# A change to a kernel

A Trainium2 kernel in Tile for eight cores. Each change is traced through the code before it is run; then its result is given, and at the end why.

## The inputs

From the reference program:

~~~python
kernel_name = 'mk_adj_preln_d2_adj_128_8f1b4a'
~~~

The reference program's inputs, by name, type and shape, before any split over the cores:

~~~text
x: bfloat16 [16, 1024, 128]
adj: bfloat16 [1024, 1024]
L0_gnn_weight: bfloat16 [128, 128]
L0_gnn_bias: bfloat16 [128]
L1_gnn_w3_w: bfloat16 [128, 256]
L1_gnn_w3_b: bfloat16 [128]
L1_gnn_u3_w: bfloat16 [128, 128]
L1_gnn_u3_b: bfloat16 [128]
L1_gnn_w4_w: bfloat16 [128, 256]
L1_gnn_w4_b: bfloat16 [128]
L1_gnn_w5_w: bfloat16 [128, 256]
L1_gnn_w5_b: bfloat16 [128]
L1_gnn_u5_w: bfloat16 [128, 128]
L1_gnn_u5_b: bfloat16 [128]
~~~

## The kernel

This version passes the check below.

~~~python
from contextlib import ExitStack
from concourse import bass, mybir
from concourse.libnrt import ArmIdentity
from concourse.masks import make_identity
from concourse.kernels.custom_comms.operand import get_peer_info
BF = mybir.dt.bfloat16
F16 = mybir.dt.float16
F32 = mybir.dt.float32
ENG = mybir.EngineType
ACT = mybir.ActivationFunctionType
ALU = mybir.AluOpType
EPS = 1e-5
N, D, NB, NT, NH = 1024, 128, 2, 8, 2
HN = N // NH
STEPS = 5
CORES = 8
ARMS = 128
def input_shard_spec():
    return {"x": (("core_a", "core_b", "hbm"), None, None)}
def kernel(tc, ins, outs):
    nc = tc.nc
    x, adj, out = ins["x"][:, :, :], ins["adj"][:, :], outs[0][:, :, :]
    with ExitStack() as es:
        cst = es.enter_context(tc.tile_pool(name="cst", bufs=1))
        wk = es.enter_context(tc.tile_pool(name="wk", bufs=3))
        ps = es.enter_context(tc.tile_pool(name="ps", bufs=1, space=bass.MemoryType.PSUM))
        ident = cst.tile([128, 128], BF, name="ident")
        make_identity(nc, ident[:])
        identh = cst.tile([128, 128], F16, name="identh")
        nc.gpsimd.tensor_copy(identh[:], ident[:])
        eps = cst.tile([128, 1], F32, name="eps")
        warm = cst.tile([128, 1], F32, name="warm")
        nc.vector.memset(eps[:], EPS)
        nc.scalar.activation(out=warm[:], in_=eps[:], func=ACT.Sqrt)
        xs = [cst.tile([128, NT, D], BF, name=f"xs{b}") for b in range(NB)]
        adjn = [cst.tile([128, N], BF, name=f"adjn{t}") for t in range(NT)]
        adj_v = adj.rearrange("(p t) m -> p t m", t=NT)
        x_v = x.rearrange("b (p t) d -> b p t d", t=NT)
        w0 = cst.tile([128, D], BF, name="w0")
        w3 = cst.tile([128, 2 * D], BF, name="w3")
        w4 = cst.tile([128, 2 * D], BF, name="w4")
        w5 = cst.tile([128, 2 * D], BF, name="w5")
        u3 = cst.tile([128, D], BF, name="u3")
        u5 = cst.tile([128, D], BF, name="u5")
        b0 = cst.tile([128, D], BF, name="b0")
        bias = cst.tile([128, 5], BF, name="bias")
        nc.sync.dma_start(out=xs[0][:, 0:4], in_=x_v[0, :, 0:4])
        nc.sync.dma_start(out=xs[0][:, 4:8], in_=x_v[0, :, 4:8])
        nc.sync.dma_start(out=xs[1][:], in_=x_v[1])
        for t in range(NT):
            nc.sync.dma_start(out=adjn[t][:], in_=adj_v[:, t, :])
        nc.scalar.dma_start(out=b0[:], in_=ins["L0_gnn_bias"][:].rearrange("(a d) -> a d", a=1).broadcast_to([128, D]))
        nc.scalar.dma_start(out=w0[:], in_=ins["L0_gnn_weight"][:, :])
        for t, n in ((w4, "L1_gnn_w4_w"), (w3, "L1_gnn_w3_w"), (w5, "L1_gnn_w5_w"),
                     (u3, "L1_gnn_u3_w"), (u5, "L1_gnn_u5_w")):
            nc.sync.dma_start(out=t[:], in_=ins[n][:, :])
        for i, n in enumerate(("w3_b", "w4_b", "w5_b", "u3_b", "u5_b")):
            nc.sync.dma_start(out=bias[:, i:i + 1], in_=ins["L1_gnn_" + n][:].rearrange("(d a) -> d a", a=1))
        adjT = [cst.tile([128, NT, HN], BF, name=f"adjT{hf}") for hf in range(NH)]
        h0 = [cst.tile([128, NT, D], F16, name=f"h0{b}") for b in range(NB)]
        xb = cst.tile([128, NT, NB, D], F32, name="xb")
        x1 = cst.tile([128, NT, NB, D], F32, name="x1")
        hN = [[[cst.tile([128, 4, D], F16, name=f"hN{i}{b}{hf}") for hf in range(NH)] for b in range(NB)] for i in range(2)]
        hT = [[cst.tile([128, HN], F16, name=f"hT{b}{hf}") for hf in range(NH)] for b in range(NB)]
        class LN:
            def __init__(self, n, src, dst):
                self.n, self.src, self.dst = n, src, dst
                self.st = wk.tile([128, n, 6], F32, name=f"st{n}")
                self.mv = wk.tile([128, n, 2], F32, name=f"mv{n}")
                self.sd = wk.tile([128, n], F32, name=f"sd{n}")
                self.rs = wk.tile([128, n], F32, name=f"rs{n}")
                self.nm = wk.tile([128, n], F32, name=f"nm{n}")
            def stats(self, it):
                for i in it:
                    nc.vector.bn_stats(out=self.st[:, i, :], in_=self.src(i))
                for i in it:
                    nc.vector.bn_aggr(out=self.mv[:, i, :], in_=self.st[:, i, :])
            def sqrt(self):
                nc.scalar.activation(out=self.sd[:], in_=self.mv[:, :, 1], func=ACT.Sqrt, bias=eps[:])
            def coef(self):
                nc.vector.reciprocal(self.rs[:], self.sd[:])
                nc.vector.scalar_tensor_tensor(out=self.nm[:], in0=self.mv[:, :, 0], scalar=-1.0, in1=self.rs[:],
                                               op0=ALU.mult, op1=ALU.mult)
            def norm_act(self, it):
                for i in it:
                    nc.scalar.activation(out=self.dst(i), in_=self.src(i), func=ACT.Relu, bias=self.nm[:, i:i + 1],
                                         scale=self.rs[:, i:i + 1])
            def norm_ts(self, eng, it):
                for i in it:
                    eng.tensor_scalar(self.dst(i), self.src(i), self.rs[:, i:i + 1], self.nm[:, i:i + 1], op0=ALU.mult, op1=ALU.add)
        tp, mp, gp, mt, ln2 = {}, {}, {}, {}, {}
        def adj_t(tn):
            v = adjn[tn][:].rearrange("p (q t) -> p t q", t=NT)
            tp[tn] = ps.tile([128, NT, 128], BF, name=f"tp{tn}", tag=f"T{tn % 2}")
            for j in range(NT):
                nc.tensor.transpose(tp[tn][:, j], v[:, j], ident[:])
        def aT(tn):
            return adjT[tn // 4][:, :, (tn % 4) * 128:(tn % 4 + 1) * 128]
        def mm(b, tn):
            if tn not in mp:
                mp[tn] = ps.tile([128, NB, 128], F32, name=f"mp{tn}", tag=("M0", "M1", "C0", "C1")[tn % 4])
            for k in range(NT):
                nc.tensor.matmul(mp[tn][:, b], lhsT=h0[b][:, k], rhs=aT(tn)[:, k], start=(k == 0), stop=(k == NT - 1))
        def mcopy(tn):
            mt[tn] = wk.tile([128, NB, 128], BF, name="mT0")
            nc.scalar.copy(mt[tn][:], mp[tn][:])
        def w0_mm(tn):
            gp[tn] = ps.tile([128, NB, D], F32, name=f"gp{tn}", tag=f"G{tn % 2}")
            for b in range(NB):
                nc.tensor.matmul(gp[tn][:, b], lhsT=mt[tn][:, b], rhs=w0[:], start=True, stop=True)
        def x1_add(tn):
            nc.vector.tensor_add(x1[:, tn], gp[tn][:], xb[:, tn])
            ln2[tn] = LN(NB, lambda b: x1[:, tn, b], lambda b: hN[0][b][tn // 4][:, tn % 4])
            ln2[tn].stats(range(NB))
        def xb_add(b, hf):
            nc.gpsimd.tensor_add(xb[:, hf * 4:hf * 4 + 4, b], xs[b][:, hf * 4:hf * 4 + 4],
                                 b0[:].rearrange("p (a d) -> p a d", a=1).broadcast_to([128, 4, D]))
        w3s = cst.tile([128, D], F32, name="w3s")
        w4s = cst.tile([128, D], F32, name="w4s")
        wb = cst.tile([128, 3, D], F16, name="wb")
        bz = cst.tile([128, 3], F32, name="bz")
        def weights_pool():
            nc.gpsimd.tensor_add(w3s[:], w3[:, 0:D], w3[:, D:2 * D])
            nc.gpsimd.tensor_add(w4s[:], w4[:, 0:D], w4[:, D:2 * D])
            nc.gpsimd.tensor_copy(wb[:, 0], w4s[:])
            nc.gpsimd.tensor_sub(wb[:, 1], w3s[:], w4s[:])
            nc.gpsimd.tensor_add(wb[:, 2], w5[:, 0:D], w5[:, D:2 * D])
            nc.gpsimd.tensor_add(bz[:, 0:1], bias[:, 0:1], bias[:, 3:4])
            nc.gpsimd.tensor_add(bz[:, 1:2], bias[:, 1:2], bias[:, 3:4])
            nc.gpsimd.tensor_add(bz[:, 2:3], bias[:, 2:3], bias[:, 4:5])
        with tc.manual_schedule(engines={ENG.PE, ENG.DVE, ENG.Activation, ENG.Pool}):
            wp = ps.tile([128, 128], F32, name="wp", tag="C1")
            for j in range(24):
                nc.tensor.matmul(wp[:], lhsT=ident[:], rhs=ident[:], start=True, stop=True)
            la = LN(NT, lambda i: xs[0][:, i], lambda i: h0[0][:, i])
            lb = LN(NT, lambda i: xs[1][:, i], lambda i: h0[1][:, i])
            la.stats(range(0, 4))
            la.stats(range(4, 8))
            adj_t(0)
            la.sqrt()
            lb.stats((0, 1))
            la.coef()
            la.norm_ts(nc.gpsimd, (6, 7))
            la.norm_ts(nc.vector, (3, 4, 5))
            la.norm_act((0, 1, 2))
            lb.stats((2, ))
            nc.vector.tensor_scalar_max(h0[0][:, 3:8], h0[0][:, 3:8], 0.0)
            adj_t(1)
            nc.scalar.copy(aT(0), tp[0][:])
            mm(0, 0)
            lb.stats(range(3, 8))
            xb_add(0, 0)
            xb_add(1, 0)
            lb.sqrt()
            nc.vector.tensor_copy(aT(1), tp[1][:])
            adj_t(2)
            mm(0, 1)
            lb.coef()
            lb.norm_ts(nc.gpsimd, (6, 7))
            lb.norm_ts(nc.vector, (3, 4, 5))
            lb.norm_act((0, 1, 2))
            adj_t(3)
            nc.vector.tensor_copy(aT(2), tp[2][:])
            nc.vector.tensor_scalar_max(h0[1][:, 3:8], h0[1][:, 3:8], 0.0)
            nc.scalar.copy(aT(3), tp[3][:])
            mm(0, 2)
            xb_add(0, 1)
            xb_add(1, 1)
            weights_pool()
            for i in range(NT + 1):
                if i < NT:
                    if i >= 4:
                        mm(0, i)
                    mm(1, i)
                    if i == 0:
                        mm(0, 3)
                if i < NT:
                    mcopy(i)
                if i < 4:
                    adj_t(i + 4)
                    if i == 1:
                        nc.scalar.copy(aT(i + 4), tp[i + 4][:])
                    else:
                        nc.vector.tensor_copy(aT(i + 4), tp[i + 4][:])
                if 2 <= i <= NT:
                    ln2[i - 2].sqrt()
                if i >= 3:
                    ln2[i - 3].norm_act(range(NB))
                if 1 <= i <= NT:
                    w0_mm(i - 1)
                    x1_add(i - 1)
                if i == NT:
                    ln2[i - 1].sqrt()
                if 2 <= i <= NT:
                    ln2[i - 2].coef()
                if i == NT:
                    ln2[i - 1].coef()
                    for j in (i - 2, i - 1):
                        ln2[j].norm_act((0, ))
                        ln2[j].norm_ts(nc.vector, (1, ))
                        nc.vector.tensor_scalar_max(ln2[j].dst(1), ln2[j].dst(1), 0.0)
                if i == 5:
                    ph = ps.tile([128, 3, 128], F16, name="wph", tag="T0")
                    pb = ps.tile([128, 2, 128], BF, name="wpb", tag="T1")
                    for j in range(3):
                        nc.tensor.transpose(ph[:, j], wb[:, j], identh[:])
                    for j, u in enumerate((u3, u5)):
                        nc.tensor.transpose(pb[:, j], u[:], ident[:])
                    wh = cst.tile([128, 3, 128], F16, name="wh")
                    ub = cst.tile([128, 2, 128], BF, name="ub")
                    nc.scalar.copy(wh[:], ph[:])
                    nc.scalar.copy(ub[:], pb[:])
        wT = {"w4": wh[:, 0], "wd": wh[:, 1], "w5": wh[:, 2], "u3": ub[:, 0], "u5": ub[:, 1]}
        for hf in range(NH):
            for b in range(NB):
                p = ps.tile([128, 4, 128], F16, name="T", tag=f"T{b}")
                for j in range(4):
                    nc.tensor.transpose(p[:, j], hN[0][b][hf][:, j], identh[:])
                nc.vector.tensor_copy(hT[b][hf][:], p[:].rearrange("p a b -> p (a b)"))
        def unit(s, b, hf, lo, w, tiles):
            sl = slice(lo, lo + w)
            nt = w // 128
            M, G, C = (t[:, sl] for t in tiles[:3])
            hn = hN[s % 2][b]
            for t in range(NT):
                nc.tensor.matmul(M, lhsT=hn[t // 4][:, t % 4, :], rhs=adjT[hf][:, t, sl], start=(t == 0), stop=(t == NT - 1))
            mT = wk.tile([128, w], BF, name=f"mT{w}")
            nc.vector.tensor_copy(mT[:], M)
            h = hT[b][hf][:, sl]
            nc.tensor.matmul(G, lhsT=wT["u3"], rhs=h, start=True, stop=False)
            nc.tensor.matmul(G, lhsT=wT["w4"], rhs=mT[:], start=False, stop=True)
            r = wk.tile([128, w], F16, name=f"r{w}")
            nc.scalar.activation(out=r[:], in_=G, func=ACT.Sigmoid, bias=bz[:, 1:2])
            rh = wk.tile([128, w], F16, name=f"rh{w}")
            nc.vector.tensor_mul(rh[:], r[:], h)
            nc.tensor.matmul(G, lhsT=wT["wd"], rhs=mT[:], start=False, stop=True, skip_group_check=True)
            z = wk.tile([128, w], F16, name=f"z{w}")
            nc.scalar.activation(out=z[:], in_=G, func=ACT.Sigmoid, bias=bz[:, 0:1])
            nc.tensor.matmul(C, lhsT=wT["w5"], rhs=mT[:], start=True, stop=False)
            nc.tensor.matmul(C, lhsT=wT["u5"], rhs=rh[:], start=False, stop=True)
            hv = wk.tile([128, w], F16, name=f"hv{w}")
            df = wk.tile([128, w], F16, name=f"df{w}")
            if s == STEPS - 1 and b == NB - 1:
                nc.vector.tensor_mul(df[:], z[:], h)
                nc.vector.tensor_sub(df[:], h, df[:])
                nc.scalar.activation(out=hv[:], in_=C, func=ACT.Tanh, bias=bz[:, 2:3])
                nc.vector.tensor_mul(hv[:], z[:], hv[:])
                for j in range(nt):
                    js = slice(j * 128, (j + 1) * 128)
                    o = tiles[3][:, lo + j * 128:lo + (j + 1) * 128]
                    nc.tensor.matmul(o, lhsT=df[:, js], rhs=identh[:], start=True, stop=False)
                    nc.tensor.matmul(o, lhsT=hv[:, js], rhs=identh[:], start=False, stop=True)
            else:
                nc.scalar.activation(out=hv[:], in_=C, func=ACT.Tanh, bias=bz[:, 2:3])
                nc.vector.tensor_sub(df[:], hv[:], h)
                nc.vector.tensor_mul(df[:], df[:], z[:])
                nc.vector.tensor_add(h, df[:], h)
                for j in range(nt):
                    nc.tensor.transpose(tiles[3][:, lo + j * 128:lo + (j + 1) * 128], h[:, j * 128:(j + 1) * 128], identh[:])
            hnew = tiles[3][:, sl].rearrange("p (t d) -> p t d", d=D)
            if s < STEPS - 1:
                nc.vector.tensor_copy(hN[(s + 1) % 2][b][hf][:, lo // 128:lo // 128 + nt], hnew)
            else:
                res = cst.tile([128, w], BF, name=f"res{b}{hf}{lo}")
                t0 = hf * 4 + lo // 128
                nc.vector.tensor_add(res[:].rearrange("p (t d) -> p t d", d=D), hnew, x1[:, t0:t0 + nt, b])
                pieces.append((b, hf * HN + lo, w, res))
        pieces = []
        for s in range(STEPS):
            for b in range(NB):
                for hf in range(NH):
                    last = s == STEPS - 1 and b == NB - 1
                    tags = "MGM" if s == 0 and b == 0 else "CGC" if s == 0 else "MGC"
                    tiles = [ps.tile([128, HN], F32, name=n, tag=f"{g}{hf}") for n, g in zip("MGC", tags)]
                    tiles.append(ps.tile([128, HN], F32 if last else F16, name="Tl" if last else "T", tag=f"T{hf}"))
                    for lo, w in (((0, 256), (256, 256)) if last and hf else ((0, HN), )):
                        unit(s, b, hf, lo, w, tiles)
        pa_of = {}
        for k in range(ARMS):
            a = ArmIdentity(k, n=ARMS)
            pa_of[a.logical] = a.pa
        every = [cst.tile([128, CORES, p[2]], BF, name=f"every{i}") for i, p in enumerate(pieces)]
        out_v = out.rearrange("(r b) (p t) d -> b p r (t d)", b=NB, t=NT)
        with tc.collective(replica_groups=[list(range(CORES))], sems=len(pieces), shared_outs=[e[:] for e in every]) as cc:
            for i, (b, lo, w, res) in enumerate(pieces):
                for arm in tc.SwitchCoreId([ENG.Pool, ENG.SP], n=ARMS):
                    rank = arm.logical % CORES
                    root = pa_of[arm.logical - rank]
                    if rank:
                        peer = get_peer_info(arm.pa, root)
                        cc.remote_dma(every[i][:, rank, :], res[:], remote_sem=cc.sems[i], pid=peer.peer_pid,
                                      routing_id=peer.peer_routing_id, dma_engine_mask=peer.peer_dma_mask)
                    else:
                        if i == 0:
                            cc.wait_entry_barrier(synchronizes=[])
                        total = sum(bin(get_peer_info(pa_of[arm.logical + k], root).peer_dma_mask).count("1")
                                    for k in range(1, CORES))
                        cc.wait_inc(cc.sems[i], total, acquire=[every[i][:]])
                        nc.sync.dma_start(out=out_v[b, :, 0, lo:lo + w], in_=res[:])
                        nc.sync.dma_start(out=out_v[b, :, 1:, lo:lo + w], in_=every[i][:, 1:, :])
~~~

## The check

Each version is built for the chip and then run in the instruction-level simulator with its race detector on. The run must end, and the outputs must be finite and agree with the reference within bounds. A version can fail by a data race, a semaphore race, a deadlock, NaN or inf, wrong values, a read of memory that it has not written, or a refusal by the build. The simulator fills memory that was never written with NaN and refuses most reads of bytes that still belong to an earlier tile. Tile gives a tile its slot at its first write; tiles of one tag take their slots in the order in which the code first writes them, while other ready work may be reordered; a deadlock over slots is found when the kernel is built. The race detector takes semaphore waits and drains, with what follows from them, as order. Queue order serves between TensorE's matmuls and transposes, except in the row-tile case below; on another engine it does not order a compute instruction's write after an earlier compute instruction's read, whatever the distance. It also counts as data races, when nothing orders them, two engines on one PSUM bank and 32-partition quadrant, reads included; two matmuls from different row tiles of one tiling mode into one bank and quadrant; and two Pool instructions in which different Q7 cores both read or both write the same 16 partitions, the cores being counted from each operand's start partition. A wait on an engine's compute instruction covers its earlier compute instructions. Most reads of SBUF or PSUM bytes last written under another tensor's name are refused, padding included.

## Change 1, to the kernel above

~~~diff
--- before.py
+++ after.py
@@ -91,7 +91,7 @@
         tp, mp, gp, mt, ln2 = {}, {}, {}, {}, {}
         def adj_t(tn):
             v = adjn[tn][:].rearrange("p (q t) -> p t q", t=NT)
-            tp[tn] = ps.tile([128, NT, 128], BF, name=f"tp{tn}", tag=f"T{tn % 2}")
+            tp[tn] = ps.tile([128, NT, 128], BF, name=f"tp{tn}", tag=("T0", "T1", "G0", "G1")[tn % 4])
             for j in range(NT):
                 nc.tensor.transpose(tp[tn][:, j], v[:, j], ident[:])
         def aT(tn):
@@ -140,30 +140,34 @@
             la.sqrt()
             lb.stats((0, 1))
             la.coef()
-            la.norm_ts(nc.gpsimd, (6, 7))
-            la.norm_ts(nc.vector, (3, 4, 5))
+            la.norm_ts(nc.gpsimd, (5, 6, 7))
+            la.norm_ts(nc.vector, (3, 4))
             la.norm_act((0, 1, 2))
-            lb.stats((2, ))
+            lb.stats((2, 3))
+            adj_t(1)
+            adj_t(2)
+            adj_t(3)
             nc.vector.tensor_scalar_max(h0[0][:, 3:8], h0[0][:, 3:8], 0.0)
-            adj_t(1)
             nc.scalar.copy(aT(0), tp[0][:])
             mm(0, 0)
-            lb.stats(range(3, 8))
+            lb.stats(range(4, 8))
+            nc.scalar.copy(aT(1), tp[1][:])
+            adj_t(4)
+            mm(0, 1)
+            lb.sqrt()
+            nc.vector.tensor_copy(aT(2), tp[2][:])
             xb_add(0, 0)
-            xb_add(1, 0)
-            lb.sqrt()
-            nc.vector.tensor_copy(aT(1), tp[1][:])
-            adj_t(2)
-            mm(0, 1)
+            adj_t(5)
+            mm(0, 2)
             lb.coef()
             lb.norm_ts(nc.gpsimd, (6, 7))
             lb.norm_ts(nc.vector, (3, 4, 5))
             lb.norm_act((0, 1, 2))
-            adj_t(3)
-            nc.vector.tensor_copy(aT(2), tp[2][:])
+            nc.vector.tensor_copy(aT(3), tp[3][:])
+            adj_t(6)
+            mm(0, 3)
             nc.vector.tensor_scalar_max(h0[1][:, 3:8], h0[1][:, 3:8], 0.0)
-            nc.scalar.copy(aT(3), tp[3][:])
-            mm(0, 2)
+            xb_add(1, 0)
             xb_add(0, 1)
             xb_add(1, 1)
             weights_pool()
@@ -172,13 +176,12 @@
                     if i >= 4:
                         mm(0, i)
                     mm(1, i)
-                    if i == 0:
-                        mm(0, 3)
                 if i < NT:
                     mcopy(i)
                 if i < 4:
-                    adj_t(i + 4)
-                    if i == 1:
+                    if i == 0:
+                        adj_t(7)
+                    if i in (0, 2):
                         nc.scalar.copy(aT(i + 4), tp[i + 4][:])
                     else:
                         nc.vector.tensor_copy(aT(i + 4), tp[i + 4][:])
@@ -225,7 +228,10 @@
             for t in range(NT):
                 nc.tensor.matmul(M, lhsT=hn[t // 4][:, t % 4, :], rhs=adjT[hf][:, t, sl], start=(t == 0), stop=(t == NT - 1))
             mT = wk.tile([128, w], BF, name=f"mT{w}")
-            nc.vector.tensor_copy(mT[:], M)
+            if s == STEPS - 1:
+                nc.scalar.copy(mT[:], M)
+            else:
+                nc.vector.tensor_copy(mT[:], M)
             h = hT[b][hf][:, sl]
             nc.tensor.matmul(G, lhsT=wT["u3"], rhs=h, start=True, stop=False)
             nc.tensor.matmul(G, lhsT=wT["w4"], rhs=mT[:], start=False, stop=True)
@@ -273,7 +279,7 @@
                     tags = "MGM" if s == 0 and b == 0 else "CGC" if s == 0 else "MGC"
                     tiles = [ps.tile([128, HN], F32, name=n, tag=f"{g}{hf}") for n, g in zip("MGC", tags)]
                     tiles.append(ps.tile([128, HN], F32 if last else F16, name="Tl" if last else "T", tag=f"T{hf}"))
-                    for lo, w in (((0, 256), (256, 256)) if last and hf else ((0, HN), )):
+                    for lo, w in (((0, 256), (256, 256)) if s == STEPS - 1 else ((0, HN), )):
                         unit(s, b, hf, lo, w, tiles)
         pa_of = {}
         for k in range(ARMS):
~~~

### Trace

1. The hunks, in order.
 - `adj_t`: the tag of `tp[tn]` goes from T0/T1 to T0, T1, G0, G1 by `tn % 4`. The pool `ps` has `bufs=1`, so each tag has one slot.
 - Prologue: `la` index 5 moves from DVE to Pool. `lb.stats` splits into (0,1), (2,3), 4..7. `adj_t(1..6)`, `mm(0,0..3)`, the copies `aT(0..3)` and the `xb_add` calls are re-ordered.
 - Loop: `mm(0, 3)` at i=0 is removed; only `adj_t(7)` remains, at i=0. The copies of `aT(4)` and `aT(6)` go to ACT, those of `aT(5)` and `aT(7)` to DVE.
 - `unit`: at the last step the `mT` copy moves from DVE to ACT.
 - Last step: all four (b, hf) pairs run as two 256-wide units, so there are eight `pieces`, and `sems=len(pieces)` becomes 8.

2. PSUM sizes. `tp` is 8 × 128 × 2 = 2048 bytes, one bank. `gp` and `mp` are 2 × 128 × 4 = 1024 bytes, padded to a bank. The tags are T0, T1, G0, G1, M0, M1, C0, C1, eight banks in all, as many as the chip has. No tag is added, so space is unchanged.

3. Prologue indices. Pool normalises 5, 6, 7, DVE 3, 4, and ACT 0, 1, 2, which covers all eight. `tensor_scalar_max(h0[0][:, 3:8], ...)` still comes after both writers. `lb.stats` covers 0..7 before `lb.sqrt()`. Pool's operands are `xs`, `rs`, `nm` and `h0`, all SBUF, so the larger Pool share is legal.

4. Prologue slots, by tag. Is each earlier tile's reader issued before the next tile's first write?
 - T0: tp0 is read by `nc.scalar.copy(aT(0), tp[0][:])`, written before `adj_t(4)`.
 - T1: tp1 is read by `nc.scalar.copy(aT(1), tp[1][:])`, before `adj_t(5)`.
 - G0: tp2 is read by `nc.vector.tensor_copy(aT(2), tp[2][:])`, before `adj_t(6)`.
 - G1: tp3 is read by `nc.vector.tensor_copy(aT(3), tp[3][:])`, before `adj_t(7)` at i=0.
 Those reads depend on the transposes of tp0..tp3 and on earlier DVE and ACT work that needs no later PE instruction. `mm(0,0)` needs `h0[0]` and `aT(0)`, both produced without anything later on PE. The prologue therefore runs through.

5. The mp slots. `mm(0,0..3)` takes M0, M1, C0, C1; C1 was held by `wp`, which has only PE writes. `mm(0,3)` now comes before the loop, after the copy of `aT(3)`, and i=0 no longer repeats it, so `mp[3][:, 0]` is accumulated once. `mm(0,4)` at i=4 needs M0 free, and `mcopy(0)` at i=0 gave it up. This part is sound.

6. Now the G tags inside the loop. `w0_mm(tn)` allocates `gp[tn]` with `tag=f"G{tn % 2}"`. After the change the G0 sequence is tp2, tp6, gp0, gp2, and so on; G1 is tp3, tp7, gp1, gp3. The tile tp6 was written by `adj_t(6)` before the loop. When is it read? The copy in trip i reads `tp[i + 4]`, so tp6 is read at i=2, by `nc.scalar.copy`, and tp7 at i=3, by `nc.vector.tensor_copy`.

7. Run the first trips on PE and ACT, with the block's `tc.manual_schedule(engines={ENG.PE, ENG.DVE, ENG.Activation, ENG.Pool})` taken to hold each engine to the written order.
 - i=0: PE `mm(1,0)`, `adj_t(7)`. ACT `mcopy(0)`, copy `aT(4)` from tp4.
 - i=1: PE `mm(1,1)`, then `w0_mm(0)`. ACT `mcopy(1)`. DVE copy `aT(5)` from tp5, then `x1_add(0)`.
 - i=2: PE `mm(1,2)`, then `w0_mm(1)`. ACT `mcopy(2)`, then copy `aT(6)` from tp6.

8. Question: can `w0_mm(0)` at i=1 obtain G0? Its slot is held by tp6 until the ACT copy of `aT(6)` in trip 2. On ACT that copy stands behind `nc.scalar.copy(mt[tn][:], mp[tn][:])` with tn=2. That copy reads the whole of `mp[2]`, including half b=1, which `mm(1, 2)` writes. On PE `mm(1, 2)` stands behind `w0_mm(0)`. The cycle is: `w0_mm(0)` waits for the release of tp6; that release waits for `mcopy(2)`; `mcopy(2)` waits for `mm(1,2)`; `mm(1,2)` is behind `w0_mm(0)`.

9. Does a line break the cycle? `mm(0,2)` stands in the prologue, but only for b=0; `mm(1,2)` stays in trip 2. No other reader or second G0 slot exists, because `bufs=1`. In the earlier code G0 and G1 held no `tp` tile, and each loop copy followed its own `adj_t(i + 4)` at once, so this edge is new.

10. The same test on G1: `w0_mm(1)` at i=2 needs tp7 released, by the DVE copy at i=3. On DVE, `x1_add(1)` at i=2 stands before that copy and reads `gp[1]`. That is a second, independent cycle of the same kind. Moving only one of the copies would not have removed both.

11. Could free re-ordering rescue it? The copy of `aT(6)` is ready early, since tp6 and `adjT[1]` have no other obstacle. A scheduler free to hoist it would succeed. The block names PE, DVE and Activation as manually scheduled, so the hoist is not available on the reading in step 7. The definition of `manual_schedule` is not printed; that is the remaining uncertainty.

12. The last-step changes. ACT may read PSUM, so `nc.scalar.copy(mT[:], M)` from an fp32 bank to a bf16 SBUF tile is legal. At s=4 two 256-wide units share the M, G, C and T banks. The Trainium skill's PSUM page says a second opening matmul clears the first group's bits over the whole bank. If the low half's `wd` or `u5` matmul ran after the high half's opener on that bank, the low partial sum would be overwritten. Written order finishes the low unit first; outside the manual block re-ordering might interleave them, and this is only possible, not certain.

13. Pieces: eight `res` tiles of 256 columns occupy as many bytes as before, and `every` totals 8 × 8 × 256 × 2 = 32 KiB, the same total. Names `res{b}{hf}{lo}` are distinct, with lo 0 or 256. Each piece has its own semaphore and its own wait in the root arm.

14. Weighing: two slot cycles, G0 at `w0_mm(0)` and G1 at `w0_mm(1)`, exist on every schedule that keeps the written order, and G0 is met first. The interleaving in step 12 is merely possible and later. The forecast is a deadlock over slots, found when the kernel is built.

Verdict before the run: it deadlocks (chance of passing: 4 in 100).

### Result

The version deadlocked.

~~~text
concourse.bass_interp.DeadlockException: Deadlock detected!
Tile gp0_416 (needed by I-417, InstMatmult from kernel.py::110) is waiting for a slot of tag 'G0' of pool 'ps' (bufs=1); all of that tag's slots are held by tp6_355.
If the tiles on a line above must be live at the same time, raise bufs= for their tag or give some of them another tag.
Core 0, ins I-418, InstMatmult from kernel.py::110 deadlocked waiting for instruction I-417, InstMatmult from kernel.py::110 to start in instruction I-418
Core 0, ins I-419, InstTensorTensor from kernel.py::112 deadlocked waiting for instruction I-418, InstMatmult from kernel.py::110 to complete in instruction I-419
Core 0, ins I-419, InstTensorTensor from kernel.py::112 deadlocked waiting for instruction I-417, InstMatmult from kernel.py::110 to complete in instruction I-419
Core 0, ins I-425, InstBNStats from kernel.py::75 deadlocked waiting for instruction I-419, InstTensorTensor from kernel.py::112 to complete in instruction I-425
Core 0, ins I-426, InstBNStats from kernel.py::75 deadlocked waiting for instruction I-419, InstTensorTensor from kernel.py::112 to complete in instruction I-426
Core 0, ins I-426, InstBNStats from kernel.py::75 deadlocked waiting for instruction I-425, InstBNStats from kernel.py::75 to start in instruction I-426
Core 0, ins I-427, InstBNStatsAggregate from kernel.py::77 deadlocked waiting for instruction I-425, InstBNStats from kernel.py::75 to complete in instruction I-427
Core 0, ins I-427, InstBNStatsAggregate from kernel.py::77 deadlocked waiting for instruction I-426, InstBNStats from kernel.py::75 to start in instruction I-427
Core 0, ins I-428, InstBNStatsAggregate from kernel.py::77 deadlocked waiting for instruction I-427,
~~~

## Trying a fix

Step 8 found it: gp0_416 needs slot 'G0', held by tp6_355, whose reader stands in trip 2 behind mcopy(2). Step 10 names the twin on G1. The repair tried here issues aT(6)'s copy before w0_mm(0) and aT(7)'s before w0_mm(1), keeping the new tags.

~~~diff
--- before.py
+++ after.py
@@ -179,11 +179,11 @@
                 if i < NT:
                     mcopy(i)
-                if i < 4:
-                    if i == 0:
-                        adj_t(7)
-                    if i in (0, 2):
-                        nc.scalar.copy(aT(i + 4), tp[i + 4][:])
-                    else:
-                        nc.vector.tensor_copy(aT(i + 4), tp[i + 4][:])
+                if i == 0:
+                    adj_t(7)
+                    for t in (4, 6):
+                        nc.scalar.copy(aT(t), tp[t][:])
+                if i == 1:
+                    for t in (5, 7):
+                        nc.vector.tensor_copy(aT(t), tp[t][:])
                 if 2 <= i <= NT:
                     ln2[i - 2].sqrt()
~~~

ACT now reads tp4 and tp6 in trip 0, DVE tp5 and tp7 in trip 1, so both G slots are free before their gp writers and no read waits for later PE work. No space is added. The split last step could hide a second fault, but each high opener waits for the low half's read of its bank, which follows the low group's last matmul. The eight collective semaphores remain a small risk. Chance of passing: 86 in 100.

The patched version passed the check.

The run confirms that the patched version builds and passes the check, with both G tags shared; it was not run on a chip. The patch cures the slot cycles and keeps every tag and engine choice of change 1. `mcopy(1)` now queues behind the copy of `tp6`.

## Why change 1 failed

The rule comes from the pool: with `bufs=1` a tag serves one tile at a time, so the last reader of the old tile may not depend on work queued behind the first write of the next. Before change 1 no `tp` tile used G0 or G1, and each copy in the loop directly followed its own `adj_t(i + 4)`. The `gp` tiles had those two slots to themselves in the block.

On a chip. The build stops while the instructions are being ordered, so no program exists and nothing reaches a chip.

The trace in hindsight. Steps 6 to 8 decided it, and they hold. Step 7 assumed the meaning of `manual_schedule`, whose definition is not printed; the deadlock agrees with that reading. The second cycle, of step 10, follows from the code but is absent from the message as printed; the patched version moves the copy of `tp7` as well. The doubt in step 12 concerns lines that the patch leaves alone, and the patched version passed. There the high half's opener on G or C comes after the low half's last read of that bank, which itself follows the low group's last matmul, since accesses by two engines to one bank of a tile are kept in order. The interleaving that step 12 and step 14 call possible is therefore excluded.

To carry over. When a change lends a one-slot tag to another tile, find that tile's last reader, and check that neither the reader nor, where its engine is held to the written order, any instruction ahead of it there depends on work queued behind the next tile's first write.
